# A change to a kernel

A Trainium2 kernel in raw Bass. Each change is traced through the code before it is run; then its result is given, and at the end why.

## The inputs

From the reference program:

~~~python
kernel_name = 'mk_sandwich_d1_jaxref_r8_0d89ff'
~~~

The reference program's inputs, by name, type and shape:

~~~text
L0_attn_x: float32 [16, 256, 128]
L0_attn_w_qkv: float32 [128, 384]
L0_attn_w_out: float32 [128, 128]
L0_attn_b_out: float32 [128]
L0_ffn_ln1_w: float32 [2, 128]
L0_ffn_ln1_b: float32 [2, 128]
L0_ffn_ln2_w: float32 [2, 128]
L0_ffn_ln2_b: float32 [2, 128]
L0_ffn_wq: float32 [2, 128, 128]
L0_ffn_wk: float32 [2, 128, 128]
L0_ffn_wv: float32 [2, 128, 128]
L0_ffn_wo: float32 [2, 128, 128]
L0_ffn_bq: float32 [2, 128]
L0_ffn_bk: float32 [2, 128]
L0_ffn_bv: float32 [2, 128]
L0_ffn_bo: float32 [2, 128]
L0_ffn_gate_w: float32 [2, 128, 8]
L0_ffn_gate_b: float32 [2, 8]
L0_ffn_e_w1: float32 [2, 8, 128, 512]
L0_ffn_e_b1: float32 [2, 8, 512]
L0_ffn_e_w2: float32 [2, 8, 512, 128]
L0_ffn_e_b2: float32 [2, 8, 128]
~~~

## The kernel

This version passes the check below. Parts that the changes do not touch are left out, as marked.

~~~python
from contextlib import ExitStack
import numpy as np
import concourse.bass as bass
from concourse import mybir
ALU = mybir.AluOpType
ACT = mybir.ActivationFunctionType
AX = mybir.AxisListType
F32 = mybir.dt.float32
BF16 = mybir.dt.bfloat16
I32 = mybir.dt.int32
U32 = mybir.dt.uint32
P = 128
H = 16
HD = P // H
HG = 4
NG = H // HG
E = 8
TOP = 2
# ... lines 19 to 29 left out
NTOP, NPLACE = 6, 7
def need(eng, sem, value):
    if isinstance(value, int) and value <= 0:
        return
    eng.wait_ge(sem, value)
def build(nc, x_in, w_qk, w_v, w_o, b_qk, b_v, b_o, ln1, ln2, gate_w, gate_b, e_w1, e_b1, e_w2, e_b2, out):
    B, T, D = x_in.shape
    assert D == P and T == 2 * P and B % 2 == 0 and B >= 10
    L, _, _, DFF = e_w1.shape
# ... lines 39 to 44 left out
    with ExitStack() as ctx:
        def sb(name, shape, dt=F32):
            return ctx.enter_context(nc.sbuf_tensor(name, shape, dt))
        def sem(name):
# ... lines 49 to 54 stand in the diff
        fold_bank = [pv_bank[:, n * P:(n + 1) * P] for n in range(3)]
        x_all = sb("x_all", [P, NT, P])
        f_all = sb("f_all", [P, NT, P])
        hT_all = sb("hT_all", [P, NT * P])
# ... lines 59 to 66 left out
        gw_s = sb("gw_s", [P, L, E])
        gb_s = sb("gb_s", [P, L, E])
# ... lines 69 to 71 left out
        ident = sb("ident", [P, P])
        identb = sb("identb", [P, P], BF16)
        maskneg = sb("maskneg", [P, HG, P], BF16)
        ones = sb("ones", [P, P])
# ... lines 76 to 81 left out
        xT = sb("xT", [P, 2, T])
        qkf = sb("qkf", [P, 2, T])
        rest = sb("rest", [P, 2, T])
        parts = sb("parts", [P, 2, 2, 3, T], BF16)
        stack = sb("stack", [P, 2, H, 2, T], BF16)
# ... lines 87 to 89 left out
        mT = sb("mT", [2 * HG, 2, T], BF16)
        prob1 = sb("prob1", [P, 2, HG, P])
        prob0 = sb("prob0", [P, 2, HG, T])
        oT = sb("oT", [P, 2, NG, T])
        rden = sb("rden", [P, 2, H])
        on = sb("on", [P, 2, 2, P])
        onT = sb("onT", [P, 2, T])
# ... lines 97 to 105 left out
        hT = sb("hT", [P, 2, T])
        logits = sb("logits", [P, B, E])
        hmean = sb("hmean", [P, B])
        gtmp = sb("gtmp", [P, 4, B, E])
        gsm = sb("gsm", [P, 7, B])
        hid = prob0
        chosen = sb("chosen", [P, TOP, B], I32)
# ... lines 113 to 118 stand in the diff
        lgt = sb("lgt", [P, 2, E])
        mx = sb("mx", [P, 2, 8])
        mi = sb("mi", [P, 2, 8], U32)
        gap_all = sb("gap_all", [P, NT])
# ... lines 123 to 135 left out
        assert max(JOBS * E, NT * TOP * E) <= 2 * HG * P and JOBS % 4 == 0
# ... lines 137 to 139 left out
        job_e, job_row = sb("job_e", [P, JOBS], I32), sb("job_row", [P, JOBS], I32)
        pad_row = sb("pad_row", [P, E], I32)
        y_at_all = sb("y_at_all", [P, NT, TOP], U32)
        zeros = sb("zeros", [P, P])
# ... lines 144 to 150 stand in the diff
        y_routed = nc.dram_tensor("y_routed", [JOBS * P, P], F32, kind="Internal").ap()
        const_ok, waited = sem("const_ok"), sem("waited")
        vconst_ok, qstack_ok, kstack_ok = sem("vconst_ok"), sem("qstack_ok"), sem("kstack_ok")
        x_first, x_rest = sem("x_first"), sem("x_rest")
        small_ld, later_ld = sem("small_ld"), sem("later_ld")
        expert_ld = [sem("expert_ld0"), sem("expert_ld1")]
# ... lines 157 to 162 left out
        max_ps, max_done, negmax = sem("max_ps"), sem("max_done"), sem("negmax")
# ... lines 164 to 167 left out
        hT_ps, hT_sb, lg_ps, lg_sb = sem("hT_ps"), sem("hT_sb"), sem("lg_ps"), sem("lg_sb")
        gate_v, gate_a, gate_p = sem("gate_v"), sem("gate_a"), sem("gate_p")
# ... lines 170 to 176 left out
        xjT_ps, xjT_sb, yj_sb = sem("xjT_ps"), sem("xjT_sb"), sem("yj_sb")
# ... lines 178 to 188 left out
        def item(step, d):
            n, par, phase, lo, hi = step
            if isinstance(n, int):
                v = n + d
                return Item(v, v % 2, v // B) if lo <= v < hi else None
            return Item(n + d, (par + d) % 2, phase)
        def step_phase(step):
            n, par, phase, lo, hi = step
            return 2 if lo == 2 * B else 1
        def group(step, k, lag):
            d, g = divmod(k - lag, NG)
            return item(step, d), g
        def run_steps(eng, slot, lo, hi):
            def peeled(a, b):
                for n in range(a, b):
                    for k in range(NG):
                        slot((n, n % 2, None, lo, hi), k)
            at = lo - (3 if hi == 3 * B else 2)
            for phase in range(lo // B, hi // B):
                first, last = phase * B + (6 if phase == 1 else 4), phase * B + B - (4 if phase == 2 else 2)
                peeled(at, first)
                with eng.Fori(first, last - 1, 2) as n:
                    for d in range(2):
# ... lines 212 to 218 stand in the diff
                n = (at[0] - step) * NG + k if isinstance(at[0], int) else -1
# ... lines 220 to 225 stand in the diff
            return 12 * i.v + 3 * g + u + 1
        def stack_ready(i):
            return 8 * STACK_DMAS * (i.v + (2 if i.par == 0 else 1))
        def rows_ready(i, g):
            return 32 * i.v + 16 * (g // 2 + 1)
        def pe_max(i, g, u):
# ... lines 232 to 234 left out
            need(pe, max_done, unit(i, g, u) - 2)
            bk = max_bank[(g + u) % 2]
# ... lines 237 to 243 left out
            else:
                o = bk[:].rearrange("p (h k) -> p h k", h=2)
                nc.tensor.matmul(o[:, :, P:T], identb[:], maskneg[:, 0:2], start=True, stop=False,
                                 skip_group_check=True)
                for h in range(2):
                    hh = p0 + 2 * (u - 1) + h
                    m = nc.tensor.matmul(o[:, h], q[:, hh, P:T], k[:, hh, :],
                                         start=False, stop=True, skip_group_check=True)
            m.then_inc(max_ps, 1)
        def pe_scores(i, g, u):
# ... lines 254 to 259 left out
            if u == 0:
                for h in range(HG):
                    m = nc.tensor.matmul(bk[:, h * P:(h + 1) * P], k[:, p0 + h, P:T], q[:, p0 + h, P:T],
                                         start=True, stop=True)
            else:
                for h in range(2):
                    hh = p0 + 2 * (u - 1) + h
                    m = nc.tensor.matmul(bk[:, h * T:(h + 1) * T], k[:, hh, 0:P], q[:, hh, :],
                                         start=True, stop=True)
            m.then_inc(sT_ps, 1)
        def pe_values(i, g):
# ... lines 271 to 274 left out
            for kb in range(2):
                for h in range(HG):
                    o = pv_bank[32 * h:32 * h + 32, kb * P:T]
# ... lines 278 to 290 left out
        def pe_xT(i):
            pe.wait_ge(xn_ok, 2 * i.v + 2)
            need(pe, qkf_sb, 4 * i.v)
            for j in range(2):
                m = nc.tensor.transpose(pre_bank[:, j * P:(j + 1) * P], xn[:, i.par, j], ident[:])
            m.then_inc(xT_ps, 1)
        def pe_qk(i):
            pe.wait_ge(xT_sb, i.v + 1)
            if i.v - 4 >= B if isinstance(i.v, int) else i.phase > 0:
                pe.wait_ge(hT_sb, i.v - 4 - B + 1)
            for t in range(2):
                m = nc.tensor.matmul(pre_bank[:, t * T:(t + 1) * T], wqk_s[:, i.phase, t], xT[:, i.par],
# ... lines 303 to 309 left out
        def pe_o1(i, qb):
# ... lines 311 to 315 left out
            for g in range(NG):
                m = nc.tensor.transpose(post_bank[:, g * P:(g + 1) * P], oT[:, i.par, g, qb * P:(qb + 1) * P],
                                        ident[:])
            m.then_inc(o1_ps, 1)
        def pe_o2(i):
            pe.wait_ge(attn_n, 4 * i.v + 4)
            for qb in range(2):
                m = nc.tensor.transpose(post_bank[:, qb * P:(qb + 1) * P], on[:, i.par, qb], ident[:])
# ... lines 324 to 330 left out
        def pe_hT(i):
            pe.wait_ge(res, NRES * i.v + NRES)
            end = (2 if i.v < 2 * B else 3) * B if isinstance(i.v, int) else None
            pe.wait_ge(qkf_sb, 4 * (min(i.v + 4, end) if end else i.v + 4))
            for j in range(2):
                m = nc.tensor.transpose(pre_bank[:, T + j * P:T + (j + 1) * P], hn[:, i.par, j], ident[:])
            m.then_inc(hT_ps, 1)
        def pe_logits(i):
            pe.wait_ge(hT_sb, i.v - B + 1)
            need(pe, lg_sb, i.v - B)
            for j in range(2):
                m = nc.tensor.matmul(lg_bank[:, j * E:(j + 1) * E], hT[:, i.par, j * P:(j + 1) * P],
                                     gw_s[:, 0], start=True, stop=True)
# ... lines 344 to 354 left out
        def pe_slot(step, k):
            first = item(step, -4)
            cur, nxt, nxt2, old, older, oldest = (item(step, d) for d in (0, 1, 2, -1, -2, -3))
            (ie, ge), (iv, gv), (im, gm) = group(step, k, 2), group(step, k, 3), group(step, k, 1)
            if cur:
                pe_max(cur, k, 0)
# ... lines 361 to 364 left out
            if k == 3 and old:
                if oldest and oldest.phase == 1:
                    pe.wait_ge(lg_sb, oldest.v - B + 1)
# ... lines 368 to 376 left out
            if cur:
                pe_max(cur, k, 1)
# ... lines 379 to 384 left out
            if cur:
                pe_max(cur, k, 2)
# ... lines 387 to 402 left out
            if k == 3 and older and older.phase > 0 and nxt2:
                pe.wait_ge(hT_sb, older.v - B + 1)
# ... lines 405 to 408 left out
        def act_exp(i, g, u):
# ... lines 410 to 417 left out
            nc.scalar.activation(o, s, ACT.Exp, scale=SCALE).then_inc(exp_done, 1)
        def act_oT(i, g):
# ... lines 420 to 422 left out
            nc.scalar.copy(oT[:, i.par, g], pv_bank[:, 0:T]).then_inc(ot_sb, 1)
# ... lines 424 to 427 left out
        def act_qk(i, t):
# ... lines 429 to 432 left out
            for o in (qkf[:, t], parts[:, i.par, t, 0]):
                nc.scalar.activation(o, pre_bank[:, t * T:(t + 1) * T], ACT.Identity,
                                     bias=bqk_s[:, i.phase, t:t + 1]).then_inc(qkf_sb, 1)
        def act_values(i):
            act.wait_ge(v_ps, i.v + 1)
            need(act, pv_ps, 4 * (i.v - 2) + 4)
            if isinstance(i.v, int) and i.v == 0:
# ... lines 440 to 442 left out
        def pe_fold_T():
            pe.wait_ge(later_ld, LATER)
            for n in range(3):
                m = nc.tensor.transpose(fold_bank[n], bv_s[:, n], ident[:])
# ... lines 447 to 456 left out
        def dve_fold():
            dve.wait_ge(fold_ps, 2)
            for n in range(3):
                nc.vector.tensor_tensor(bo_s[:, n], fold_bank[n], bo_s[:, n], ALU.add).then_inc(bo_ok, 1)
# ... lines 461 to 463 left out
        def act_slot(step, k):
            cur, nxt, nxt2, old, older = (item(step, d) for d in (0, 1, 2, -1, -2))
# ... lines 466 to 480 left out
            if k == 0 and older:
                act.wait_ge(o2_ps, older.v + 1)
                need(act, o3_ps, older.v - 1)
                nc.scalar.copy(onT[:, older.par], post_bank[:, 0:T]).then_inc(onT_sb, 1)
            if k == 3 and older and older.phase > 0:
# ... lines 486 to 489 left out
                else:
                    rows = hT_all[:, bass.ds(older.b * T, T)]
                nc.scalar.activation(rows, pre_bank[:, T:2 * T], ACT.Identity,
                                     scale=ln2_s[:, older.phase - 1, 0:1], bias=ln2_s[:, older.phase - 1, 1:2])\
                  .then_inc(hT_sb, 1)
# ... lines 495 to 498 left out
            if k == 3 and nxt2:
                act.wait_ge(xT_ps, nxt2.v + 1)
                need(act, v_ps, nxt2.v - 1)
                nc.scalar.activation(xT[:, nxt2.par], pre_bank[:, 0:T], ACT.Identity,
                                     scale=ln1_s[:, nxt2.phase, 0:1], bias=ln1_s[:, nxt2.phase, 1:2])\
                  .then_inc(xT_sb, 1)
        def dve_reduce(i, g, u):
# ... lines 506 to 508 left out
            bk = max_bank[(g + u) % 2]
# ... lines 510 to 513 left out
            nc.vector.tensor_reduce(o, s, AX.X, ALU.max, negate=True).then_inc(max_done, 1)
        def dve_split_max(i, g):
            G = 4 * i.v + g
            dve.wait_ge(max_done, unit(i, g, 2))
# ... lines 518 to 520 left out
            nc.vector.tensor_tensor(mparts[:, g % 2, :, 1], negm[:, g % 2], mparts[:, g % 2, :, 0],
                                    ALU.subtract).then_inc(negmax, 1)
        def dve_norm(i, qb):
# ... lines 524 to 526 left out
            nc.vector.reciprocal(rden[:, qb], o[:, :, HD]).then_inc(attn_n, 1)
            dve.wait_ge(attn_n, 4 * i.v + 2 * qb + 1)
            nc.vector.tensor_tensor(on[:, i.par, qb].rearrange("p (h d) -> p h d", d=HD), o[:, :, 0:HD],
                                    rden[:, qb].unsqueeze(2).to_broadcast([P, H, HD]),
                                    ALU.mult).then_inc(attn_n, 1)
# ... lines 532 to 545 left out
        def dve_normal(dst, src, mv, r, s, last=1):
            for j in range(2):
                nc.vector.tensor_scalar(dst[j], src[j], mv[:, j, 0:1], r[:, j:j + 1],
                                        ALU.subtract, ALU.mult).then_inc(s, last if j else 1)
        def dve_residual(i):
            base = NRES * i.v
            dve.wait_ge(o3_ps, i.v + 1)
            nc.vector.tensor_tensor(att[:, i.par], post_bank[:, 0:T].rearrange("p (j d) -> p j d", j=2),
                                    bo_s[:, i.phase:i.phase + 1].to_broadcast([P, 2, P]),
                                    ALU.add).then_inc(res, 1)
            if i.phase > 0:
                dve.wait_ge(res, base + 1)
                nc.vector.tensor_tensor(pair(f_all, i), pair(f_all, i), att[:, i.par], ALU.add).then_inc(res, 1)
# ... lines 559 to 577 left out
        def dve_x(i):
            dve.wait_ge(res, NRES * i.v + 7)
            nc.vector.tensor_tensor(pair(x_all, i), pair(x_all, i), att[:, i.par], ALU.add).then_inc(res, 1)
# ... lines 581 to 583 left out
        def dve_logits(i):
            dve.wait_ge(lg_ps, i.v - B + 1)
            need(dve, top, NTOP * (i.v - B))
            nc.vector.tensor_tensor(lgt[:], lg_bank.rearrange("p (j e) -> p j e", j=2),
                                    gb_s[:, 0:1].to_broadcast([P, 2, E]), ALU.add).then_inc(lg_sb, 1)
        def dve_top(i, piece):
            u = i.v - B
            at = NTOP * u
            if piece == 0:
                dve.wait_ge(lg_sb, u + 1)
                need(dve, top, at)
# ... lines 595 to 597 left out
            elif piece == 1:
                dve.wait_ge(top, at + 2)
# ... lines 600 to 603 left out
                nc.vector.tensor_tensor(gap, mx[:, :, 1], mx[:, :, 0], ALU.subtract).then_inc(top, 1)
            else:
                dve.wait_ge(top, at + 4)
                alone(dve)
                nc.vector.tensor_copy(expert_all[:, bass.ds(2 * i.b, 2)], mi[:, :, 0:TOP]).then_inc(top, 1)
        def dve_place(i, piece):
            u = i.v - B
            at = NPLACE * u
            expert = expert_all[:, bass.ds(2 * i.b, 2)]
            place = place_all[:, bass.ds(2 * i.b, 2)]
            if piece == 0:
                dve.wait_ge(top, NTOP * u + NTOP)
                need(dve, placed, at)
                alone(dve)
                nc.vector.tensor_tensor(onehot[:].rearrange("p t r e -> p (t r) e"),
                                        expert.rearrange("p t r -> p (t r)").unsqueeze(2)
                                        .to_broadcast([P, 2 * TOP, E]),
                                        iota_e[:].unsqueeze(1).to_broadcast([P, 2 * TOP, E]),
                                        ALU.is_equal).then_inc(placed, 1)
            elif piece == 1:
                dve.wait_ge(placed, at + 1)
                need(dve, rank_ps, u)
                nc.vector.tensor_tensor(either[:], onehot[:, :, 0], onehot[:, :, 1], ALU.add).then_inc(placed, 1)
            elif piece == 2:
                dve.wait_ge(rank_ps, u + 1)
                nc.vector.tensor_tensor(places[:], rank_bank.rearrange("p (t e) -> p t e", t=2),
                                        counts[:].unsqueeze(1).to_broadcast([P, 2, E]), ALU.add)\
                  .then_inc(placed, 1)
                dve.wait_ge(placed, at + 3)
                nc.vector.tensor_tensor(counts[:], sum_bank, counts[:], ALU.add).then_inc(placed, 1)
            elif piece == 3:
                dve.wait_ge(placed, at + 4)
                for t in range(2):
                    m = nc.vector.tensor_tensor(picked[:, t], onehot[:, t],
                                                places[:, t:t + 1].to_broadcast([P, TOP, E]), ALU.mult)
                m.then_inc(placed, 1)
            elif piece == 4:
                dve.wait_ge(placed, at + 5)
                nc.vector.tensor_reduce(place, picked[:], AX.X, ALU.add).then_inc(placed, 1)
            else:
                dve.wait_ge(placed, at + 6)
                need(dve, x_sent[i.par], sent(i) - 16 * 2 * TOP)
                nc.vector.scalar_tensor_tensor(out=x_at[:, i.par], in0=expert, scalar=float(REG), in1=place,
                                               op0=ALU.mult, op1=ALU.add).then_inc(placed, 1)
        def sent(i):
            return 8 * 2 * TOP * (i.v - B + (2 if i.par == 0 else 1))
        def dve_combine(i, rank):
# ... lines 651 to 655 left out
            for t, f in enumerate(tiles(f_all, i)):
                nc.vector.scalar_tensor_tensor(out=f, in0=y_got[:, i.par, t, rank],
                                               scalar=weight_all[:, bass.ds(2 * i.b + t, 1), rank], in1=f,
                                               op0=ALU.mult, op1=ALU.add).then_inc(combined, 1)
        def fetched(i):
            return 8 * 2 * TOP * (i.v - 2 * B + (2 if i.par == 0 else 1))
        def dve_mean(i):
            dve.wait_ge(hT_sb, i.v - B + 1)
            nc.vector.tensor_reduce(hmean[:, bass.ds(i.b, 1)], hT_all[:, bass.ds(i.b * T, T)], AX.X,
                                    ALU.add).then_inc(lg_sb, 1)
        def dve_input(i):
            if i.phase == 0:
                dve.wait_ge(*((x_first, 16) if isinstance(i.v, int) and i.v < 4 else (x_rest, 16)))
# ... lines 669 to 673 left out
        def dve_slot(step, k):
            cur, nxt, nxt2, old, older, oldest, first = (item(step, d) for d in (0, 1, 2, -1, -2, -3, -4))
            ranked, placing = oldest and oldest.phase == 1, first and first.phase == 1
            if cur:
                dve_reduce(cur, k, 0)
# ... lines 679 to 701 left out
            if cur:
                dve_reduce(cur, k, 1)
# ... lines 704 to 720 left out
            if cur:
                dve_reduce(cur, k, 2)
                dve_split_max(cur, k)
# ... lines 724 to 740 left out
        def pool_rstd(mv, r, s, base, last=1):
            alone(pool)
            nc.gpsimd.tensor_scalar(r, mv[:, :, 1], EPS, None, ALU.add).then_inc(s, 1)
            pool.wait_ge(s, base + 1)
            nc.gpsimd.tensor_tensor(r, r, power[:], ALU.pow).then_inc(s, last)
# ... lines 746 to 751 left out
        def pool_rest(i):
# ... lines 753 to 756 left out
            nc.gpsimd.tensor_tensor(rest[:], qkf[:], parts[:, i.par, :, 0], ALU.subtract).then_inc(split, 1)
        def pool_part(i):
            pool.wait_ge(split, NSPLIT * i.v + 2)
            alone(pool)
            nc.gpsimd.tensor_tensor(parts[:, i.par, :, 2], rest[:], parts[:, i.par, :, 1],
                                    ALU.subtract).then_inc(split, 1)
        def pool_send(i, n):
            t, rank = divmod(n, TOP)
# ... lines 765 to 771 left out
        def pool_fetch(i, n):
            u = i.v - 2 * B
            t, rank = divmod(n, TOP)
            if n == 0:
                pool.wait_ge(table, NTABLE)
                if isinstance(i.v, int) and i.b < 2:
# ... lines 778 to 789 left out
        def pool_slot(step, k):
# ... lines 791 to 815 left out
            if sending and sending.phase == 1:
                pool_send(sending, (k + 1) % NG)
# ... lines 818 to 848 left out
                sp_stack(nxt, range(2, 6))
            if k == 3 and nxt:
                sp_stack(nxt, range(6, TERMS))
# ... lines 852 to 857 stand in the diff
            def step(ins):
                n[0] += 1
                ins.then_inc(table, 1)
                dve.wait_ge(table, n[0])
# ... lines 862 to 868 left out
            step(nc.vector.tensor_copy(t, counts[:].unsqueeze(2).to_broadcast([P, E, MAXJ])))
            step(nc.vector.scalar_tensor_tensor(out=t, in0=t, scalar=1.0 / P,
                                                in1=iota_j[:, 0:MAXJ].unsqueeze(1).to_broadcast([P, E, MAXJ]),
                                                op0=ALU.mult, op1=ALU.is_gt))
            step(nc.vector.tensor_reduce(nj[:], t, AX.X, ALU.add))
            t = view([P, E, E])
            step(nc.vector.tensor_tensor(t, earlier[:], nj[:].unsqueeze(1).to_broadcast([P, E, E]), ALU.mult))
            step(nc.vector.tensor_reduce(js[:], t, AX.X, ALU.add))
            step(nc.vector.tensor_tensor(total[:], js[:, E - 1:E], nj[:, E - 1:E], ALU.add))
            t = view([P, JOBS, E])
            mask, start, row, spare, idle = (jt[:, i] for i in range(5))
            jobs_wide = iota_j[:].unsqueeze(2).to_broadcast([P, JOBS, E])
            starts = js[:].unsqueeze(1).to_broadcast([P, JOBS, E])
            step(nc.vector.tensor_tensor(t, jobs_wide, starts, ALU.is_ge))
            step(nc.vector.tensor_reduce(mask, t, AX.X, ALU.add))
            step(nc.vector.tensor_tensor(t, t, starts, ALU.mult))
            step(nc.vector.tensor_reduce(start, t, AX.X, ALU.max))
            step(nc.vector.tensor_scalar(job_e[:], mask, 1.0, None, ALU.subtract))
            step(nc.vector.tensor_tensor(row, iota_j[:], start, ALU.subtract))
            step(nc.vector.tensor_scalar(spare, mask, 1.0, float(REG), ALU.subtract, ALU.mult))
            step(nc.vector.scalar_tensor_tensor(out=row, in0=row, scalar=float(P), in1=spare, op0=ALU.mult,
                                                op1=ALU.add))
            step(nc.vector.tensor_tensor(idle, iota_j[:], total[:].to_broadcast([P, JOBS]), ALU.is_ge))
            step(nc.vector.tensor_scalar(row, row, float(E * REG), None, ALU.min))
            step(nc.vector.scalar_tensor_tensor(out=job_row[:], in0=idle, scalar=float(E * REG), in1=row,
                                                op0=ALU.mult, op1=ALU.max))
            step(nc.vector.scalar_tensor_tensor(out=pad_row[:], in0=iota_e[:], scalar=float(REG), in1=counts[:],
                                                op0=ALU.mult, op1=ALU.add))
            assert n[0] == NTABLE_JOBS
            t = view([P, NT * TOP, E])
            flat = [a[:].rearrange("p t r -> p (t r)") for a in (expert_all, place_all, y_at_all)]
            step(nc.vector.tensor_copy(t, flat[0].unsqueeze(2).to_broadcast([P, NT * TOP, E])))
            step(nc.vector.tensor_tensor(t, t, iota_e[:].unsqueeze(1).to_broadcast([P, NT * TOP, E]), ALU.is_equal))
            step(nc.vector.tensor_tensor(t, t, js[:].unsqueeze(1).to_broadcast([P, NT * TOP, E]), ALU.mult))
            step(nc.vector.tensor_reduce(flat[0], t, AX.X, ALU.add))
            step(nc.vector.scalar_tensor_tensor(out=flat[2], in0=flat[0], scalar=float(P), in1=flat[1],
                                                op0=ALU.mult, op1=ALU.add))
            dve.wait_ge(gate_a, 1)
            step(nc.vector.tensor_scalar(weight_all[:, :, 0], gap_all[:], 1.0, None, ALU.add))
            step(nc.vector.reciprocal(weight_all[:, :, 0], weight_all[:, :, 0]))
            step(nc.vector.tensor_tensor(weight_all[:, :, 1], gap_all[:], weight_all[:, :, 0], ALU.mult))
            assert n[0] == NTABLE
# ... lines 911 to 964 stand in the diff
            for c in range(FC):
                m = nc.tensor.matmul(bank[2 * par + c // 2][:, (c % 2) * T:(c % 2) * T + width],
                                     w1_job[:, par, c * P:(c + 1) * P], rows, start=True, stop=True)
                if c % 2:
                    m.then_inc(h_ps, 1)
        def pe_output(j, par, tiles_of=2):
            pe.wait_ge(w2_got, j + 1)
            pe.wait_ge(gelu_done, FC * j + FC)
# ... lines 973 to 979 stand in the diff
        def act_gelu(j, par, width=T):
            need(act, y_ps, j - 1)
            act.wait_ge(b1_got, j + 1)
            for c in range(FC):
                if c % 2 == 0:
                    act.wait_ge(h_ps, 2 * j + c // 2 + 1)
                nc.scalar.activation(hid[:, par, c, 0:width],
                                     bank[2 * par + c // 2][:, (c % 2) * T:(c % 2) * T + width],
# ... lines 988 to 993 left out
        def dve_w2(layer, j, par, e):
# ... lines 995 to 999 left out
            nc.vector.tensor_copy(b2_job[:, par:par + 1], b2_all[:, bass.ds(e, 1)]).then_inc(w2_got, 1)
# ... lines 1001 to 1006 left out
        def run_jobs(eng, body):
            for j in range(4):
                body(j, j)
            with eng.Fori(4, JOBS - 11, 4) as j:
                for m in range(4):
                    body(j + m, m)
            for j in range(JOBS - 8, JOBS):
                body(j, j % 4)
        def ahead(j, d):
            return not isinstance(j, int) or j + d < JOBS
        def times(j, m):
            return 4 * (j - m + 4)
        def pe_jobs():
            def rows_T(j, m):
# ... lines 1021 to 1027 stand in the diff
            def body(j, m):
                par = m % 2
                if ahead(j, 2):
                    rows_T(j + 2, (m + 2) % 4)
                if ahead(j, 1):
                    hidden(j + 1, 1 - par)
                pe_output(j, par, 1)
            pe.wait_ge(table, NTABLE_JOBS)
            rows_T(0, 0)
            rows_T(1, 1)
            hidden(0, 0)
            run_jobs(pe, body)
        def act_jobs():
# ... lines 1041 to 1047 stand in the diff
                if ahead(j, 2):
                    rows_T(j + 2, par)
                if ahead(j, 1):
                    act_gelu(j + 1, 1 - par, P)
# ... lines 1052 to 1054 left out
            run_jobs(act, body)
        def entry(table, j):
            return table[0:1, j:j + 1] if isinstance(j, int) else table[0:1, bass.ds(j, 1)]
        def pool_jobs():
            def body(j, m):
                if ahead(j, 2):
                    pool_w1(j + 2, m % 2, entry(job_e, j + 2))
            pool.wait_ge(expert_ld[0], 32 * E)
# ... lines 1063 to 1065 left out
            run_jobs(pool, body)
        def dve_jobs():
            def body(j, m):
                par = m % 2
                if ahead(j, 2):
                    e = expert_of(entry(job_e, j + 2))
# ... lines 1072 to 1078 stand in the diff
            dve.wait_ge(expert_ld[0], 32 * E)
            for j in range(2):
                e = expert_of(entry(job_e, j))
                dve_b1(0, j, j, e)
                dve_w2(0, j, j, e)
            run_jobs(dve, body)
        def pads(eng, experts):
            for e in experts:
                row = eng.value_load(pad_row[0:1, e:e + 1], min_val=0, max_val=E * REG - P)
                eng.dma_start(x_routed[bass.ds(row, P)], zeros[:])\
                   .then_inc(pad_dma, 16)
        def sp_jobs():
            def load(j, m):
                row = nc.sync.value_load(entry(job_row, j), min_val=0, max_val=E * REG)
                need(sp, xjT_ps, j - 3)
                alone(sp)
                sp.dma_start(xj[:, m], x_routed[bass.ds(row, P)]).then_inc(x_got[m], 16)
            def body(j, m):
                if ahead(j, 6):
                    load(j + 6, (m + 2) % 4)
                if m % 2:
                    sp.wait_ge(acc, 2 * j + 2)
                    alone(sp)
                    at = bass.ds((j - 1) * P, T)
                    sp.dma_start(y_routed[at].rearrange("(t p) d -> p t d", p=P), yj[:, m // 2])\
                      .then_inc(y_sent[m // 2], 16)
# ... lines 1105 to 1109 left out
                sp.wait_ge(x_sent[par], 8 * 2 * TOP * B)
            for j in range(6):
                load(j, j % 4)
            run_jobs(sp, body)
# ... lines 1114 to 1142 stand in the diff
            alone(dve)
            for j in range(2):
                f = f_all[:, bass.ds(2 * u + j, 1), :].rearrange("p a d -> p (a d)")
                nc.vector.bn_stats(st2[:, j], f).then_inc(fin_v, 1)
# ... lines 1147 to 1152 left out
        def dve_final_scale(u):
            need(dve, fin_n, 2 * u)
            dve.wait_ge(fin_q, 2 * u + 2)
            nc.vector.scalar_tensor_tensor(out=r2[:, 1], in0=mv2[:, 0, :, 0], scalar=-1.0, in1=r2[:, 0],
                                           op0=ALU.mult, op1=ALU.mult).then_inc(fin_p, 1)
# ... lines 1158 to 1161 left out
        def act_final(u):
# ... lines 1163 to 1165 left out
            for j in range(2):
                f = f_all[:, bass.ds(2 * u + j, 1), :].rearrange("p a d -> p (a d)")
                nc.scalar.activation(hn[:, 0, j], f, ACT.Identity, scale=r2[:, 0, j:j + 1],
                                     bias=r2[:, 1, j:j + 1]).then_inc(fin_n, 1)
        def dve_final_x(u):
            dve.wait_ge(fin_n, 2 * u + 2)
# ... lines 1172 to 1192 stand in the diff
                    weight = gsm[:, 6 - r, bass.ds(b, 1)]
                    if not last:
                        e = expert_of(chosen[0:1, r, bass.ds(b + 1, 1)])
                    need(dve, acc, 2 * j)
                    if follow:
                        (dve_final_stats, dve_final_scale)[r](b - 1)
                    dve.wait_ge(w2_got, j + 1)
                    pairs = f_all[:, bass.ds(2 * b, 2), :]
                    nc.vector.scalar_tensor_tensor(out=pairs, in0=b2_job[:, r:r + 1].to_broadcast([P, 2, P]),
                                                   scalar=weight, in1=pairs,
                                                   op0=ALU.mult, op1=ALU.add).then_inc(bias_add, 1)
                    if follow and r == 0:
                        dve_final_moments(b - 1)
                    if not last:
                        dve_b1(1, j + 2, r, e)
                    dve.wait_ge(bias_add, j - JOBS + 1)
# ... lines 1209 to 1215 stand in the diff
                        dve_w2(1, j + 2, r, e)
                if follow:
                    dve_final_x(b - 1)
            dve.wait_ge(bias_ld, 16)
            dve.wait_ge(expert_ld[1], 32 * E)
            for r in range(TOP):
# ... lines 1222 to 1232 stand in the diff
        @block.sync
        def _(_):
            sp.dma_start(x_all[:, 0:8], x_dram[:, 0:8]).then_inc(x_first, 16)
            for t, d in ((ln1_s, ln1), (wqk_s, w_qk), (wv_s, w_v)):
# ... lines 1237 to 1243 left out
            run_steps(sp, behind(sp_slot, -1, [filled]), *RUNS[0])
            sp_jobs()
            run_steps(sp, sp_slot, *RUNS[1])
            with sp.Fori(0, B) as b:
# ... lines 1248 to 1252 left out
        def _(_):
            nc.gpsimd.memset(ident[:], 0.0).then_inc(const_ok, 1)
# ... lines 1255 to 1267 left out
            nc.gpsimd.affine_select(out=ident[:], in_=ident[:], compare_op=ALU.not_equal, fill=1.0, base=0,
# ... lines 1269 to 1272 left out
            nc.gpsimd.tensor_copy(identb[:], ident[:]).then_inc(const_ok, 1)
            def fill():
                nc.gpsimd.memset(stack[:, :, :, 0].bitcast(F32), 0.0).then_inc(qstack_ok, 1)
            run_steps(pool, behind(pool_slot, -1, [fill]), *RUNS[0])
            pool_jobs()
            run_steps(pool, pool_slot, *RUNS[1])
            pool_experts()
        @block.scalar
        def _(_):
            act.dma_start(bqk_s[:], b_qk).then_inc(small_ld, 16)
            act.dma_start(bv_s[:], b_v.partition_broadcast(P)).then_inc(small_ld, 16)
            for t, d in ((bo_s, b_o), (gb_s, gate_b), (b2_all, e_b2[:, 0])):
                act.dma_start(t[:], d.partition_broadcast(P)).then_inc(later_ld, 16)
            for t, d in ((wo_s, w_o), (ln2_s, ln2), (gw_s, gate_w), (b1_s, e_b1)):
                act.dma_start(t[:], d).then_inc(later_ld, 16)
            act.wait_ge(small_ld, SMALL)
            def load_experts(l):
                def piece(n):
                    e, which = divmod(n, 2)
                    if which == 0:
                        act.dma_start(w1_s[:, e], e_w1[l, e]).then_inc(expert_ld[l], 16)
                    else:
                        act.dma_start(w2_s[:, e], e_w2[l, e].rearrange("(c p) d -> p c d", p=P))\
                           .then_inc(expert_ld[l], 16)
                return [lambda n=n: piece(n) for n in range(2 * E)]
            first, *others = load_experts(0)
# ... lines 1299 to 1302 left out
            run_steps(act, behind(act_slot, 0, [loaded, *others]), *RUNS[0])
            act_gap()
            act.wait_ge(table, NTABLE_JOBS)
            pads(act, range(E // 2, E))
            act_jobs()
# ... lines 1308 to 1315 stand in the diff
            def fill():
                nc.vector.memset(vaug[:], 0.0).then_inc(kstack_ok, 1)
                dve.wait_ge(kstack_ok, 1)
                nc.vector.memset(vaug[:, :, :, :, HD:HD + 1], 1.0).then_inc(kstack_ok, 1)
                nc.vector.memset(stack[:, :, :, 1].bitcast(F32), TWO_ONES).then_inc(kstack_ok, 1)
            nc.vector.memset(ones[:], 1.0).then_inc(vconst_ok, 1)
            nc.vector.memset(onesb[:], 1.0).then_inc(vconst_ok, 1)
            nc.vector.memset(zeros[:], 0.0).then_inc(vconst_ok, 1)
            nc.vector.memset(counts[:], 0.0).then_inc(vconst_ok, 1)
            dve.wait_ge(small_ld, SMALL)
            dve.wait_ge(const_ok, 12)
# ... lines 1327 to 1341 stand in the diff
            pe.wait_ge(const_ok, 12)
            pe.wait_ge(vconst_ok, 4)
# ... lines 1344 to 1351 stand in the diff
    from concourse.bass_utils import run_bass_kernel_spmd
    a = {k: np.ascontiguousarray(v) for k, v in inputs.items()}
    f = {k[7:]: v for k, v in a.items() if k.startswith("L0_ffn_")}
    x, w_qkv, w_out = a["L0_attn_x"], a["L0_attn_w_qkv"], a["L0_attn_w_out"]
    zero, one = np.zeros(P, x.dtype), np.ones(P, x.dtype)
# ... lines 1357 to 1392 left out
~~~

## The check

Each version is built for the chip and then run in the instruction-level simulator with its race detector on. The run must end, and the outputs must be finite and agree with the reference within bounds. A version can fail by a data race, a semaphore race, a deadlock, NaN or inf, wrong values, a read of memory that it has not written, or a refusal by the build. The simulator fills memory that was never written with NaN and refuses most reads of bytes that still belong to an earlier tile.

## Change 1, to the kernel above

~~~diff
--- before.py
+++ after.py
@@ -49,6 +49,7 @@
             return ctx.enter_context(nc.semaphore(name))
         bank = [ctx.enter_context(nc.psum_tensor(f"bank{i}", [P, 512], F32)) for i in range(8)]
         max_bank, exp_bank = bank[0:2], bank[2:4]
+        y_bank, xj_bank = (bank[4], bank[6]), (bank[5], bank[7])
         pv_bank, pre_bank, mid_bank, post_bank = bank[4:8]
         v_bank, lg_bank = mid_bank[:, T:2 * T], post_bank[:, T:T + 2 * E]
         rank_bank, sum_bank = post_bank[:, T + 4 * E:T + 6 * E], post_bank[:, T + 6 * E:T + 7 * E]
@@ -113,6 +114,7 @@
         w1_job = sb("w1_job", [P, TOP, DFF])
         w2_job = sb("w2_job", [P, TOP, FC, P])
         b1_job = sb("b1_job", [P, TOP, FC])
+        b2_job = sb("b2_job", [P, TOP, P])
         b2_all = sb("b2_all", [P, E, P])
         onesb = sb("onesb", [P, P], BF16)
         before = sb("before", [P, P], BF16)
@@ -144,7 +146,6 @@
         xj = oT[:, 0, 0:2].rearrange("p i (t d) -> p (i t) d", t=2)
         xjT = oT[:, 0, 2:4]
         yj = oT[:, 1, 0:2].rearrange("p i (t d) -> p i t d", t=2)
-        b2_job = oT[:, 1, 2].rearrange("p (i d) -> p i d", i=2)
         y_at = sb("y_at", [P, 2, 2, TOP], U32)
         y_got = sb("y_got", [P, 2, 2, TOP, P])
         x_routed = nc.dram_tensor("x_routed", [E * REG + P, P], F32, kind="Internal").ap()
@@ -212,7 +213,12 @@
                         for k in range(NG):
                             slot((n + d, d, phase, lo, hi), k)
                 at = last
-            peeled(at, hi + (6 if hi == 2 * B else 3))
+            if hi == 3 * B:
+                peeled(at, hi)
+                for k in range(NG - 1):
+                    slot((hi, hi % 2, None, lo, hi), k)
+            else:
+                peeled(at, hi + 6)
         def behind(slot, step, then):
             def both(at, k):
                 slot(at, k)
@@ -220,6 +226,8 @@
                 if 0 <= n < len(then):
                     then[n]()
             return both
+        def nothing():
+            pass
         def alone(eng):
             eng.sem_inc(waited, 1)
         def unit(i, g, u):
@@ -852,6 +860,7 @@
         block = ctx.enter_context(nc.Block())
         RUNS = [(0, 2 * B), (2 * B, 3 * B)]
         CHOSEN, G0 = 12, 15
+        EARLY = [(0, B - 2), (B - 2, B)]
         NTABLE_JOBS, NTABLE = 18, 26
         def dve_tables():
             n = [0]
@@ -911,54 +920,78 @@
         def act_gap():
             act.wait_ge(top, NTOP * B)
             nc.scalar.activation(gap_all[:], gap_all[:], ACT.Exp).then_inc(gate_a, 1)
-        def dve_gate():
-            n = [0]
-            N = B
-            dve.wait_ge(lg_sb, 2 * B)
-            nc.vector.tensor_tensor(gtmp[:, 0], hmean[:].unsqueeze(2).to_broadcast([P, B, E]),
-                                    gw_s[:, 1:2].to_broadcast([P, B, E]), ALU.mult).then_inc(gate_p, 1)
-            dve.wait_ge(gate_p, 2)
-            lg = logits[:]
-            nc.vector.scalar_tensor_tensor(out=lg, in0=pre_bank[:, 0:B * E].rearrange("p (b e) -> p b e", e=E),
-                                           scalar=1.0 / T, in1=gb_s[:, 1:2].to_broadcast([P, B, E]),
+        def gate_bank(c):
+            return (max_bank[0], pre_bank)[c]
+        def dve_gate_mean(c):
+            a, z = EARLY[c]
+            dve.wait_ge(lg_sb, B + z)
+            nc.vector.tensor_tensor(gtmp[:, 0, a:z], hmean[:, a:z].unsqueeze(2).to_broadcast([P, z - a, E]),
+                                    gw_s[:, 1:2].to_broadcast([P, z - a, E]), ALU.mult).then_inc(gate_p, 1)
+        def dve_gate(c):
+            n = [G0 * c]
+            a, z = EARLY[c]
+            N = z - a
+            dve.wait_ge(gate_p, 3 * c + 2)
+            lg = logits[:, a:z]
+            nc.vector.scalar_tensor_tensor(out=lg, in0=gate_bank(c)[:, 0:N * E].rearrange("p (b e) -> p b e", e=E),
+                                           scalar=1.0 / T, in1=gb_s[:, 1:2].to_broadcast([P, N, E]),
                                            op0=ALU.mult, op1=ALU.add).then_inc(gate_p, 1)
-            dve.wait_ge(gate_p, 3)
+            dve.wait_ge(gate_p, 3 * c + 3)
             def step(ins):
                 n[0] += 1
                 ins.then_inc(gate_v, 1)
                 dve.wait_ge(gate_v, n[0])
             def wide(i):
-                return gsm[:, i, 0:N].unsqueeze(2).to_broadcast([P, N, E])
+                return gsm[:, i, a:z].unsqueeze(2).to_broadcast([P, N, E])
             iota = iota_e[:].unsqueeze(1).to_broadcast([P, N, E])
             cur = lg
             for r in range(2):
-                t, oh = gtmp[:, 1, 0:N], gtmp[:, 2, 0:N]
-                step(nc.vector.tensor_reduce(gsm[:, r, 0:N], cur, AX.X, ALU.max))
+                t, oh = gtmp[:, 1, a:z], gtmp[:, 2, a:z]
+                step(nc.vector.tensor_reduce(gsm[:, r, a:z], cur, AX.X, ALU.max))
                 step(nc.vector.tensor_tensor(t, cur, wide(r), ALU.is_equal))
                 step(nc.vector.scalar_tensor_tensor(out=t, in0=t, scalar=-100.0, in1=iota, op0=ALU.mult,
                                                     op1=ALU.add))
-                step(nc.vector.tensor_reduce(gsm[:, 2 + r, 0:N], t, AX.X, ALU.min))
+                step(nc.vector.tensor_reduce(gsm[:, 2 + r, a:z], t, AX.X, ALU.min))
                 if r == 0:
                     step(nc.vector.tensor_tensor(oh, t, wide(2 + r), ALU.is_equal))
-                    step(nc.vector.scalar_tensor_tensor(out=gtmp[:, 3, 0:N], in0=oh, scalar=-3e38, in1=lg,
+                    step(nc.vector.scalar_tensor_tensor(out=gtmp[:, 3, a:z], in0=oh, scalar=-3e38, in1=lg,
                                                         op0=ALU.mult, op1=ALU.add))
-                    cur = gtmp[:, 3, 0:N]
-            step(nc.vector.tensor_tensor(gsm[:, 4, 0:N], gsm[:, 1, 0:N], gsm[:, 0, 0:N], ALU.subtract))
-            step(nc.vector.tensor_scalar(chosen[:], gsm[:, 2:4, 0:N], 100.0, None, ALU.add))
-            assert n[0] == CHOSEN
-            dve.wait_ge(gate_a, 2)
-            step(nc.vector.tensor_scalar(gsm[:, 6, 0:N], gsm[:, 5, 0:N], 1.0, None, ALU.add))
-            step(nc.vector.reciprocal(gsm[:, 6, 0:N], gsm[:, 6, 0:N]))
-            step(nc.vector.tensor_tensor(gsm[:, 5, 0:N], gsm[:, 5, 0:N], gsm[:, 6, 0:N], ALU.mult))
-            assert n[0] == G0
-        def act_gate():
-            act.wait_ge(gate_v, CHOSEN - 1)
-            N = B
-            nc.scalar.activation(gsm[:, 5, 0:N], gsm[:, 4, 0:N], ACT.Exp).then_inc(gate_a, 1)
-        def pe_gate():
-            pe.wait_ge(gate_p, 1)
-            nc.tensor.matmul(pre_bank[:, 0:B * E], ones[:], gtmp[:, 0, 0:B].rearrange("p b e -> p (b e)"),
+                    cur = gtmp[:, 3, a:z]
+            step(nc.vector.tensor_tensor(gsm[:, 4, a:z], gsm[:, 1, a:z], gsm[:, 0, a:z], ALU.subtract))
+            step(nc.vector.tensor_scalar(chosen[:, :, a:z], gsm[:, 2:4, a:z], 100.0, None, ALU.add))
+            assert n[0] == G0 * c + CHOSEN
+        def dve_gate_weights(c):
+            a, z = EARLY[c]
+            dve.wait_ge(gate_a, 2 + c)
+            nc.vector.tensor_scalar(gsm[:, 6, a:z], gsm[:, 5, a:z], 1.0, None, ALU.add).then_inc(gate_v, 1)
+            dve.wait_ge(gate_v, G0 * c + CHOSEN + 1)
+            nc.vector.reciprocal(gsm[:, 6, a:z], gsm[:, 6, a:z]).then_inc(gate_v, 1)
+            dve.wait_ge(gate_v, G0 * c + CHOSEN + 2)
+            nc.vector.tensor_tensor(gsm[:, 5, a:z], gsm[:, 5, a:z], gsm[:, 6, a:z], ALU.mult).then_inc(gate_v, 1)
+            dve.wait_ge(gate_v, G0 * c + CHOSEN + 3)
+        def act_gate(c):
+            a, z = EARLY[c]
+            act.wait_ge(gate_v, G0 * c + CHOSEN - 1)
+            nc.scalar.activation(gsm[:, 5, a:z], gsm[:, 4, a:z], ACT.Exp).then_inc(gate_a, 1)
+        def pe_gate(c):
+            a, z = EARLY[c]
+            pe.wait_ge(gate_p, 3 * c + 1)
+            if c == 0:
+                pe.wait_ge(max_done, 12 * 3 * B)
+            nc.tensor.matmul(gate_bank(c)[:, 0:(z - a) * E], ones[:], gtmp[:, 0, a:z].rearrange("p b e -> p (b e)"),
                              start=True, stop=True).then_inc(gate_p, 1)
+        def run_tail(eng, slot, body, gate):
+            at = 3 * B
+            for b in range(6):
+                n, k = divmod(NG - 1 + b, NG)
+                tasks = [lambda: slot((at + n, (at + n) % 2, None, 2 * B, at), k), lambda: body(b)]
+                for task in tasks[::-1] if eng is pool else tasks:
+                    task()
+            for task in [lambda: body(6), gate] if eng is pool else [gate, lambda: body(6)]:
+                task()
+            with eng.Fori(7, B - 1) as b:
+                body(b)
+            body(B - 1)
         def pe_hidden(j, par, rows, width=T):
             pe.wait_ge(w1_got, j + 1)
             need(pe, gelu_done, FC * (j - 1))
@@ -973,7 +1006,7 @@
             need(pe, acc, 2 * (j - 1))
             for t in range(tiles_of):
                 for c in range(FC):
-                    m = nc.tensor.matmul(bank[4 + par][:, t * P:(t + 1) * P],
+                    m = nc.tensor.matmul(y_bank[par][:, t * P:(t + 1) * P],
                                          hid[:, par, c, t * P:(t + 1) * P], w2_job[:, par, c],
                                          start=(c == 0), stop=(c == FC - 1))
             m.then_inc(y_ps, 1)
@@ -1021,7 +1054,7 @@
                 par = m % 2
                 pe.wait_ge(x_got[m], times(j, m))
                 need(pe, xjT_sb, j - 1)
-                nc.tensor.transpose(bank[6 + par][:, 0:P], xj[:, m], ident[:]).then_inc(xjT_ps, 1)
+                nc.tensor.transpose(xj_bank[par][:, 0:P], xj[:, m], ident[:]).then_inc(xjT_ps, 1)
             def hidden(j, par):
                 pe.wait_ge(xjT_sb, j + 1)
                 pe_hidden(j, par, xjT[:, par, 0:P], P)
@@ -1041,7 +1074,7 @@
             def rows_T(j, par):
                 act.wait_ge(xjT_ps, j + 1)
                 need(act, h_ps, 2 * j - 2)
-                nc.scalar.activation(xjT[:, par, 0:P], bank[6 + par][:, 0:P], ACT.Identity,
+                nc.scalar.activation(xjT[:, par, 0:P], xj_bank[par][:, 0:P], ACT.Identity,
                                      scale=ln2_s[:, 0, 0:1], bias=ln2_s[:, 0, 1:2]).then_inc(xjT_sb, 1)
             def body(j, m):
                 par = m % 2
@@ -1072,7 +1105,7 @@
                     dve_b1(0, j + 2, par, e)
                 dve.wait_ge(y_ps, j + 1)
                 need(dve, y_sent[m // 2], times(j, m) - 16)
-                nc.vector.tensor_tensor(yj[:, m // 2, par], bank[4 + par][:, 0:P], b2_job[:, par],
+                nc.vector.tensor_tensor(yj[:, m // 2, par], y_bank[par][:, 0:P], b2_job[:, par],
                                         ALU.add).then_inc(acc, 2)
                 if ahead(j, 2):
                     dve_w2(0, j + 2, par, e)
@@ -1114,29 +1147,27 @@
         def pe_experts():
             def rows(b):
                 return hT_all[:, bass.ds(b * T, T)]
-            def body(b, last):
+            def body(b):
+                last = isinstance(b, int) and b == B - 1
                 j = JOBS + TOP * b
                 pe_hidden(j + 1, 1, rows(b))
                 pe_output(j, 0)
                 if not last:
                     pe_hidden(j + 2, 0, rows(b + 1))
                 pe_output(j + 1, 1)
-            pe.wait_ge(hT_sb, 2 * B)
-            pe.wait_ge(gate_v, CHOSEN)
+            def gate():
+                pe_gate(1)
+                pe.wait_ge(hT_sb, 2 * B)
+            pe.wait_ge(hT_sb, 2 * B - 2)
             pe_hidden(JOBS, 0, rows(0))
-            with pe.Fori(0, B - 1) as b:
-                body(b, False)
-            body(B - 1, True)
+            run_tail(pe, pe_slot, body, gate)
         def act_experts():
             def body(b):
                 for r in range(TOP):
                     act_gelu(JOBS + TOP * b + r, r)
                 if not isinstance(b, int) or b > 0:
                     act_final(b - 1)
-            body(0)
-            body(1)
-            with act.Fori(2, B) as b:
-                body(b)
+            run_tail(act, act_slot, body, lambda: act_gate(1))
             act_final(B - 1)
         def dve_final_stats(u):
             need(dve, fin_v, 4 * u)
@@ -1172,21 +1203,19 @@
             x = x_all[:, bass.ds(2 * u, 2), :]
             nc.vector.tensor_tensor(x, x, hn[:, 0], ALU.add).then_inc(fin_x, 1)
         def pool_experts():
-            pool.wait_ge(gate_v, CHOSEN)
-            pool.wait_ge(expert_ld[1], 32 * E)
             def body(b):
                 for r in range(TOP):
                     pool_w1(JOBS + TOP * b + r, r, entry(chosen[:, r], b))
                 if not isinstance(b, int) or b > 1:
                     pool_final(b - 2)
-            for b in range(3):
-                body(b)
-            with pool.Fori(3, B) as b:
-                body(b)
+            pool.wait_ge(gate_v, CHOSEN)
+            pool.wait_ge(expert_ld[1], 32 * E)
+            run_tail(pool, pool_slot, body, lambda: pool.wait_ge(gate_v, G0 + CHOSEN))
             for b in (B - 2, B - 1):
                 pool_final(b)
         def dve_experts():
-            def body(b, last):
+            def body(b):
+                last = isinstance(b, int) and b == B - 1
                 follow = not isinstance(b, int) or b > 0
                 for r in range(TOP):
                     j = JOBS + TOP * b + r
@@ -1209,7 +1238,7 @@
                     dve.wait_ge(y_ps, j + 1)
                     for t in range(2):
                         f = f_all[:, bass.ds(2 * b + t, 1), :].rearrange("p a d -> p (a d)")
-                        nc.vector.scalar_tensor_tensor(out=f, in0=bank[4 + r][:, t * P:(t + 1) * P],
+                        nc.vector.scalar_tensor_tensor(out=f, in0=y_bank[r][:, t * P:(t + 1) * P],
                                                        scalar=weight, in1=f,
                                                        op0=ALU.mult, op1=ALU.add).then_inc(acc, 1)
                     if not last:
@@ -1222,11 +1251,11 @@
                 e = expert_of(chosen[0:1, r, 0:1])
                 dve_b1(1, JOBS + r, r, e)
                 dve_w2(1, JOBS + r, r, e)
-            body(0, False)
-            body(1, False)
-            with dve.Fori(2, B - 1) as b:
-                body(b, False)
-            body(B - 1, True)
+            def gate():
+                dve_gate_mean(1)
+                dve_gate(1)
+                dve_gate_weights(1)
+            run_tail(dve, dve_slot, body, gate)
             dve.wait_ge(acc, 2 * (JOBS + TOP * B))
             for step in (dve_final_stats, dve_final_moments, dve_final_scale, dve_final_x):
                 step(B - 1)
@@ -1308,8 +1337,9 @@
             act.wait_ge(w1_got, JOBS)
             act.wait_ge(w2_got, JOBS)
             act.dma_start(b2_all[:], e_b2[:, 1].partition_broadcast(P)).then_inc(bias_ld, 16)
-            run_steps(act, behind(act_slot, 2 * B, load_experts(1)), *RUNS[1])
-            act_gate()
+            last = 3 * B
+            run_steps(act, behind(behind(act_slot, 2 * B, load_experts(1)), last, [nothing, lambda: act_gate(0)]),
+                      *RUNS[1])
             act_experts()
         @block.vector
         def _(_):
@@ -1327,15 +1357,13 @@
             def loaded():
                 fill()
                 dve.wait_ge(later_ld, LATER)
-            def nothing():
-                pass
             def folded():
                 dve.wait_ge(bo_ok, 3)
             run_steps(dve, behind(dve_slot, -1, [loaded, *[nothing] * 4, dve_fold, folded]), *RUNS[0])
             dve_tables()
             dve_jobs()
-            run_steps(dve, dve_slot, *RUNS[1])
-            dve_gate()
+            run_steps(dve, behind(dve_slot, 3 * B, [lambda: dve_gate_mean(0), lambda: dve_gate(0),
+                                                lambda: dve_gate_weights(0)]), *RUNS[1])
             dve_experts()
         @block.tensor
         def _(_):
@@ -1344,8 +1372,7 @@
             pe.wait_ge(small_ld, SMALL)
             run_steps(pe, behind(pe_slot, 0, [pe_fold_T, pe_fold, lambda: pe.wait_ge(bo_ok, 3)]), *RUNS[0])
             pe_jobs()
-            run_steps(pe, pe_slot, *RUNS[1])
-            pe_gate()
+            run_steps(pe, behind(pe_slot, 3 * B, [lambda: pe_gate(0)]), *RUNS[1])
             pe_experts()
 def kernel(**inputs):
     import concourse.bacc as bacc
~~~

### Trace

1. Hunks in order.
- `y_bank` = banks 4 and 6, `xj_bank` = banks 5 and 7.
- `b2_job` gets its own [P, 2, P] buffer; its view of `oT[:, 1, 2]` goes.
- `run_steps` for hi = 3B stops after slot (3B, 2).
- `nothing` moves, and `EARLY` = (0, B-2), (B-2, B).
- The gate splits into `dve_gate_mean`, `dve_gate`, `dve_gate_weights`, `act_gate`, `pe_gate`, each with c, on `gate_v`, `gate_p`, `gate_a` and banks 0 and 5.
- `run_tail` interleaves six slots with expert bodies.
- Job and expert code uses the new bank names.
- The four expert functions lose their start loops and some waits; callers attach gate 0 with `behind`.

2. Which slots remain? `divmod(3 + b, 4)` for b = 0..5 gives (3B,3), (3B+1,0..3), (3B+2,0). Slots (3B+2,1..3) vanish. There `cur`, `old` and `older` are None; `oldest` = 3B-1 and `first` = 3B-2 live. The printed uses of `oldest` and `first` in `pe_slot` and `dve_slot` flags need phase 1. The call site of `dve_mean` is left out. ACT writes hT of `older` at k = 3, so 3B-1 is ready after (3B+1,3); a mean at k = 0 of the next step fits the kept slot (3B+2,0). SP's rows lag by one group and end at (3B,0).

3. Counts of gate 0. `dve.wait_ge(lg_sb, B + z)` needs 2B-2, so the mean of 3B-3, whose hT comes at (3B-1,3). This agrees with the mean being in slot (3B,0), after which `behind` runs the function. `gate_p` goes 1 (mean), 2 (PE), 3 (logits), then 4, 5, 6; the waits 3c+1, 3c+2, 3c+3 match. `gate_v`: r = 0 makes 6 steps, r = 1 makes 4, plus 2, so 12; weights bring 15 = G0, and c = 1 runs 16..27, then 30. ACT waits for 11 and 26, each the subtract. `gate_a` was 1 from `act_gap`, then 2 and 3.

4. Can gate 0 deadlock? DVE `dve_gate(0)` follows slot (3B,1) and needs PE after (3B,0). PE needs `max_done` 36B; `unit` for v = 3B-1, g = 3, u = 2 is 12(3B-1)+9+2+1 = 36B, reached at (3B-1,3). ACT runs `act_gate(0)` after (3B,1), before DVE asks at (3B,2). No cycle among these.

5. Bank 0 is shared by the gate result and `pe_hidden(JOBS, 0)`. PE's old `pe.wait_ge(gate_v, CHOSEN)` is gone. Is DVE's read ordered before the new write? `pe.wait_ge(w1_got, j + 1)` needs the weights of JOBS, which Pool copies after `pool.wait_ge(gate_v, CHOSEN)`, which follows DVE's read. The chain covers it.

6. Banks 1, 2 and 3. The last scores are at lag 2, slot (3B,1), and the values at lag 3, slot (3B,2). `hid = prob0` is rewritten by gelu, which waits for `h_ps` from a matmul issued after the last values; matmuls complete in program order by the Trainium skill's TensorE page. Banks 2 and 3 take JOBS+1 after values that used the exps of those banks. Bank 1 is clear by `max_done`.

7. Banks 4 and 6 in the tail. `pe_output` waits for gelu, and ACT's gelu follows its slot (3B,3). `act_oT` of 3B-1 must precede the o1 transposes, and the onT copy is at (3B+1,0), so the bank 4 read falls by (3B,3); its exact call site is left out. The v half of bank 6 is for `nxt`, long idle; the rest of bank 6's uses are partly unseen. Post and pre, banks 7 and 5, stay live into step 3B+1, pre through (3B+1,3), and the y tiles avoid exactly these two. `pe_gate(1)` writes bank 5 after `gate_p` 4, which follows `lg_sb` 2B and so hT of 3B-1.

8. Banks in the jobs. xj in 5 and 7 starts after `table`, which DVE reaches past phase 1. At the end DVE reads bank 6 for job JOBS-1; the next PE write there, v for 2B, follows `xT_sb`, which follows `xn_ok` for phase 2, made after DVE's jobs. Closed on that chain.

9. Does the interleave deadlock? Pool runs body(b) before its slot; the others run the slot first. PE body(b-1) needs w1 of JOBS+2b, made by Pool body(b). Pool body(b) needs the buffers freed by hidden JOBS+2b-1, the first call in PE body(b-1), and `pool_final(b - 2)` needs DVE body(b-1). Each is ahead of slot b on PE and DVE, so Pool's slot b is reached. First trip: PE issues hidden(JOBS) before slot (3B,3), needing Pool body(0), which needs gate 0, `expert_ld[1]` and finished jobs. DVE's preamble supplies b1 and w2 before slot (3B,3). Middle trip b = 2: Pool does slot (3B+1,0), then w1 of JOBS+4 and +5, then final(0); DVE's scale in body(1) waits for that and ACT's `act_final(0)` for the scale. Order holds. At b = 6 Pool does body(6) before its gate, because PE body(5) wants JOBS+12; DVE then finishes body(5) and reaches gate 1, and PE and ACT gates follow their body(5).

10. Data coverage with B >= 10. Before gate 1, DVE body(5) loads `chosen` at 6 and Pool body(6) at 6; both are below B-2 >= 8. PE body(5) reads rows(6), and `hT_sb` 2B-2 covers rows 0..B-3. After the gate PE waits for 2B and Pool for 27. Body(B-2) reads `chosen` B-1, written by then. Weights 0..B-3 are set by `dve_gate_weights(0)`.

11. Buffers now live together. `oT` is busy in slot (3B,3) while the DVE preamble writes `b2_job`; the separate buffer removes that clash. `act_final(0)` writes `hn[:, 0]` in ACT body(1); 3B-2 has even parity, and its hT copy in ACT slot (3B,3) already waited for PE's transpose. Item 3B-1 uses `hn[:, 1]`. `f_all` and `x_all` pairs 0..5 are apart from B-2 and B-1. The declarations of `st2`, `mv2`, `r2` are left out, so aliasing there cannot be read. SBUF grows 1 KiB; no total can be formed.

12. Python details: the lambdas in `run_tail` run at once, so k, n and b are current. Fori(7, B-1) and body(B-1) cover the rest; `last` is set only for an integer B-1. `behind` lists hold at most 3 entries from 3B and slots (3B,0..2) serve them. Operands of the sliced gate keep their engines; the c = 1 matmul streams 16 columns.

13. Weighing: counts, order and banks agree on the printed lines. The riskiest access is hidden(JOBS) writing bank 0 after the gate's read, closed by `pe.wait_ge(w1_got, j + 1)` behind Pool's `gate_v` wait. Left-out call sites of `dve_mean` and the final scratch are the residual risk. The forecast is a pass.

Verdict before the run: it passes the check (chance of passing: 80 in 100).

### Result

The version passed the check.

## Why change 1 passed

A near version deadlocked:

~~~text
DeadlockException: Deadlock detected!
simulate(): machine quiescent with 7 timeline(s) still parked — deadlock:
  Core 0: PL waits for DVE, DVE waits for PL.
  The program has branches, so an instruction said to be still to come may never run.
  Core 0: PL is stuck at I-4106 (TensorLoad, kernel.py:1023): gate_v (Sem149) is 15 and must be >= 27. DVE I-12730 (TensorReduce, kernel.py:950) would add 1, but comes 16 instructions after I-12688, where DVE is stuck; 14 more instructions would add to it.
[cut]
~~~

From that version to this one:

~~~diff
--- before.py
+++ after.py
@@ -988,6 +988,6 @@
                 for task in tasks[::-1] if eng is pool else tasks:
                     task()
-            gate()
-            body(6)
+            for task in [lambda: body(6), gate] if eng is pool else [gate, lambda: body(6)]:
+                task()
             with eng.Fori(7, B - 1) as b:
                 body(b)
~~~

It could most easily break where gate 1 meets the pipelined expert bodies in `run_tail`. Pool runs one body ahead of DVE and PE. Pool's body(6) copies w1 for JOBS+12 and JOBS+13, then calls `pool_final(4)`.

DVE's body(5) calls `dve_final_scale(4)`, whose `dve.wait_ge(fin_q, 2 * u + 2)` wants 10; `pool_final`'s own lines are left out, but it is the likely source. DVE also waits in body(5) for `y_ps` of JOBS+11, which PE issues only after `pe_hidden(j + 2, 0, rows(b + 1))` has JOBS+12's weights.

DVE enters gate 1 only after body(5). So Pool must finish body(6) before it waits for gate 1, as `for task in [lambda: body(6), gate] if eng is pool else [gate, lambda: body(6)]:` does.

The near version ran `gate()` first on every engine. Pool then parked on `gate_v` >= 27 = G0 + CHOSEN with the value at 15 = G0, gate 0 complete. DVE stood 16 instructions before the TensorReduce that adds next, waiting for Pool. The message does not print DVE's semaphore; likely it is `fin_q`.

The rule comes from the code: a wait may not precede, on its own engine, work the awaited engine needs first. Reading `chosen` at 6 early is safe, since gate 0 fills 0..B-3 and B >= 10.

On a chip. No chip run of this version is shown, and a pass in the simulator leaves that open.

The trace in hindsight. Step 9 decided it: at b = 6 Pool does body(6) before its gate, or PE's body(5) lacks the weights of JOBS+12. Its b = 2 trip also gives the `pool_final` to `dve_final_scale` wait, though not repeated for b = 6. Step 3's place of the mean and steps 2, 7 and 11 touched left-out lines: the `dve_mean` call, the onT and o1 order around `act_oT`, the rest of bank 6, and the final scratch. The pass settles these doubts for the simulator only.

To carry over. When a blocking gate is inserted into a pipeline whose engines run different distances ahead, place each engine's wait after the work that the gate's producer needs before reaching it; check the seam for each engine separately.
